# A change to a kernel

A Trainium2 kernel in raw Bass for eight cores. Each change is traced through the code before it is run; then its result is given, and at the end why.

## The inputs

From the reference program:

~~~python
kernel_name = 'mk_seq_postln_d1_jaxref_2048_57afba'
def setup_inputs(seed: int = 0):
    np.random.seed(seed)
    _w = jnp.asarray
    def _L0_attn_setup():
        import jax, jax.numpy as jnp
        import numpy as np
        B, SQ, H = (2, 2048, 2048)
        NH = 16
        HN = H // NH
        key = jax.random.key(seed)
        ks = jax.random.split(key, 6)
        query = jax.random.normal(ks[0], (B, SQ, H), dtype=jnp.float32)
        k_in = jax.random.normal(ks[1], (B, SQ, H), dtype=jnp.float32)
        v_in = jax.random.normal(ks[2], (B, SQ, H), dtype=jnp.float32)
        Wqkv = jax.random.normal(ks[3], (3 * H, H), dtype=jnp.float32) * (1.0 / np.sqrt(H))
        Wproj = jax.random.normal(ks[4], (H, H), dtype=jnp.float32) * (1.0 / np.sqrt(H))
        bproj = jnp.zeros((H,), dtype=jnp.float32)
        return {'query': query, 'key': k_in, 'value': v_in, 'Wqkv': Wqkv, 'Wproj': Wproj, 'bproj': bproj}
    _L0_attn_in = _L0_attn_setup()
    def _L0_ffn_setup():
        import jax, jax.numpy as jnp
        import numpy as np
        _FP4_LUT = jnp.array([0.0, 0.5, 1.0, 1.5, 2.0, 3.0, 4.0, 6.0, -0.0, -0.5, -1.0, -1.5, -2.0, -3.0, -4.0, -6.0], dtype=jnp.float32)
        GROUP_SIZE = 128
        EPS = 1e-06
        def _dequant_fp4(packed_i32, scales_f16, group_size):
            out_f, in_p = packed_i32.shape
            w = packed_i32.astype(jnp.uint32)
            shifts = jnp.arange(8, dtype=jnp.uint32) * 4
            nib = w[:, :, None] >> shifts & jnp.uint32(15)
            vals = _FP4_LUT[nib.astype(jnp.int32)].reshape(out_f, in_p * 8)
            s = scales_f16.astype(jnp.float32).T
            s_full = jnp.repeat(s, group_size, axis=1)
            return vals * s_full
        key = jax.random.key(seed)
        k1, k2, k3, k4, k5 = jax.random.split(key, 5)
        B, S, H, I = (4, 2048, 2048, 5632)
        x = jax.random.normal(k1, (B, S, H), dtype=jnp.float32)
        gate_up_packed = jax.random.randint(k2, (2 * I, H // 8), 0, 2147483647, dtype=jnp.int32)
        gate_up_scales = jax.random.uniform(k3, (H // GROUP_SIZE, 2 * I), dtype=jnp.float32).astype(jnp.float16)
        down_packed = jax.random.randint(k4, (H, I // 8), 0, 2147483647, dtype=jnp.int32)
        down_scales = jax.random.uniform(k5, (I // GROUP_SIZE, H), dtype=jnp.float32).astype(jnp.float16)
        return {'x': x, 'gate_up_packed': gate_up_packed, 'gate_up_scales': gate_up_scales, 'down_packed': down_packed, 'down_scales': down_scales}
    _L0_ffn_in = _L0_ffn_setup()
    _d = {
        "L0_attn_query": _L0_attn_in["query"],
        "L0_attn_key": _L0_attn_in["key"],
        "L0_attn_value": _L0_attn_in["value"],
        "L0_attn_Wqkv": _L0_attn_in["Wqkv"],
        "L0_attn_Wproj": _L0_attn_in["Wproj"],
        "L0_attn_bproj": _L0_attn_in["bproj"],
        "L0_ffn_gate_up_packed": _L0_ffn_in["gate_up_packed"],
        "L0_ffn_gate_up_scales": _L0_ffn_in["gate_up_scales"],
        "L0_ffn_down_packed": _L0_ffn_in["down_packed"],
        "L0_ffn_down_scales": _L0_ffn_in["down_scales"],
    }
    _x0 = _d["L0_attn_query"]
    _d["L0_attn_query"] = jax.random.normal(jax.random.fold_in(jax.random.key(seed), 1), (4, 4096, 2048), dtype=_x0.dtype)
    del _x0
    return _d
~~~

## The kernel

This version passes the check below. Parts that the changes do not touch are left out, as marked.

~~~python
import collections
import math
import numpy as np
import concourse.bass as bass
import concourse.mybir as mybir
from concourse.bass_utils import run_bass_kernel_spmd
F32 = mybir.dt.float32
F16 = mybir.dt.float16
BF16 = mybir.dt.bfloat16
I32 = mybir.dt.int32
U16 = mybir.dt.uint16
AF = mybir.ActivationFunctionType
AX = mybir.AxisListType
ALU = mybir.AluOpType
B, SQ, H, NH, HN, I = 4, 4096, 2048, 16, 128, 5632
TOK = SQ // 2
HC = H // 128
NORM = 1.0 / math.sqrt(HN)
SLOTS = 8
STEPS = 128
CHUNKS = 8
GROUPS = 40
GROUP_UNITS = 32
STEP_UNITS = 10
QBLOCKS = STEPS // 16
# ... lines 26 to 33 stand in the diff
PAIR_BANKS = (0, 2, 6, 4)
def group_offset(ch):
    return 6 * ch if ch <= 4 else 24 + 4 * (ch - 4)
def group_kinds(ch):
    return ("K0", "K1", "V0", "V1", "Q0", "Q1") if ch < 4 else ("K0", "K1", "V0", "V1")
def step_of(n):
    s, i = divmod(n, STEPS)
# ... lines 41 to 46 stand in the diff
def groups_done(n):
    if n < 0:
        return GROUPS
    s, i = divmod(n, STEPS)
# ... lines 51 to 53 left out
def weights_stored(u):
    return 16 * sum(1 if v < GU_OPS else 2 for v in range(u % 2, u + 1, 2))
# ... lines 56 to 58 left out
def res_slot(r):
    return 3 if r == TILES - 1 else r % 3
def down_base(ch, oc):
    return (ch * 4 + oc) * 14
# ... lines 63 to 76 stand in the diff
def pool_sems(nc, tag):
    return {**{n: nc.alloc_semaphore(tag + n) for n in POOL_ONE},
            **{n: several(nc, tag + n, k) for n, k in POOL_SEVERAL.items()}}
# ... lines 80 to 85 left out
class Mem:
    def __init__(self, nc):
        def dram(name, shape, dt, kind="Internal"):
            return nc.dram_tensor(name, shape, dt, kind=kind).ap()
        ein = "ExternalInput"
        self.d_x = dram("xc", [B, CHUNKS, 128, HC, 512], F32, ein)
        self.d_xrows = dram("xrows", [TOK, H], F32, ein)
# ... lines 93 to 99 stand in the diff
        self.d_dsc = dram("dsc", [2 * DN_UT, 128, 1024], F16, ein)
        self.d_out = dram("out", [TOK, H], F32, "ExternalOutput")
        self.d_ctx = dram("ctx_scr", [TOK, H], BF16)
        self.d_wgu = dram("wgu_scr", [GU_OPS, 128, 4096], BF16)
# ... lines 104 to 114 stand in the diff
        self.statY = [at(c0 + 544 + 96 * j, f"statY{j}", [128, 4, 6], F32) for j in range(4)]
        self.aggY = [at(c0 + 928 + 32 * j, f"aggY{j}", [128, 2], F32) for j in range(4)]
        self.msY = [at(c0 + 1056 + 32 * j, f"msY{j}", [128, 2], F32) for j in range(4)]
        self.rmsY = [at(c0 + 1184 + 32 * j, f"rmsY{j}", [128, 1], F32) for j in range(4)]
        self.aggF = [at(c0 + 1312 + 32 * j, f"aggF{j}", [128, 2], F32) for j in range(4)]
        self.rstdF = [at(c0 + 1440 + 32 * j, f"rstdF{j}", [128, 1], F32) for j in range(4)]
        r1 = 18112
# ... lines 122 to 129 stand in the diff
        r3 = r2 + 41088
        r4 = r3 + 41088
        r5 = r4 + 32768
        self.K = [at(r, f"K{j}", [128, 2, SQ], BF16) for j, r in enumerate((r2, r3))]
        self.V = [at(r + 16384, f"V{j}", [128, 32, 2, 129], BF16) for j, r in enumerate((r2, r3))]
        self.Q = [at(r + 32896, f"Q{j}", [128, 2, TOK], BF16) for j, r in enumerate((r2, r3))]
        self.xr = [at(r2 + 8192 * j, f"xr{j}", [128, H], F32) for j in range(2)]
        self.r1 = at(r2 + 16384, "r1", [128, H], F32)
        self.h1f = [at(r2 + 24576 + 8192 * j, f"h1f{j}", [128, H], F32) for j in range(2)]
        self.y = [at(r2 + 8192 * j, f"y{j}", [128, H], F32) for j in range(4)]
        self.wgu = [at(r3 + 8192 * j, f"wgu{j}", [128, 4, 4, 256], BF16) for j in range(WGU_RING)]
        self.pk = [at(r4 + 2048 * j, f"pk{j}", [128, 512], I32) for j in range(2)]
        self.sc = [at(r4 + 4096 + 2048 * j, f"sc{j}", [128, 1024], F16) for j in range(2)]
# ... lines 143 to 149 stand in the diff
        self.res = [at(r2 + 32768, "res0", [128, H], F32),
                    at(r3 + 32768, "res1", [128, H], F32),
                    at(r4 + 16384, "res2", [128, H], F32),
# ... lines 153 to 159 left out
        self.rcpx = at(r5 + 11648, "rcpx", [128, 4], F32)
        self.okb = at(r5 + 11680, "okb", [128, 1], BF16)
        self.flag = at(r5 + 11712, "flag", [128, 1], I32)
# ... lines 163 to 169 stand in the diff
        self.epsF = at(r5 + 10336, "epsF", [128, 1], F32)
        def psum(name, cols):
            return nc.alloc_psum_tensor(name, [128, cols], F32)
# ... lines 173 to 175 left out
    def bank(self, b):
        t, o = ((self.pS[0], b) if b < 2 else (self.pS[1], b - 2) if b < 4
                else (self.pC, b - 4) if b < 6 else (self.pJ[b - 6], 0))
        return t[:, o * 512:(o + 1) * 512]
    def weights(self, u):
        return self.bits[u % 2][:].bitcast(BF16)
def pe_projections(t, S, M, s):
    pair = s % 2
    for ch in range(CHUNKS):
        gc = s * CHUNKS + ch
        x = M.x[gc % 2]
        for k, kind in enumerate(group_kinds(ch)):
            g = s * GROUPS + group_offset(ch) + k
            out = M.bank(6 + g % 2)
            h = int(kind[1])
            if g >= 2:
                t.wait_ge(S.proj_evac, g - 1)
            if s == 0 and ch == 0 and kind == "V0":
                t.wait_ge(S.wv_in, 16)
            if s == 0 and ch == 0 and kind == "Q0":
                t.wait_ge(S.wq_in, 16)
            if s == 1 and ch == 0 and kind == "K0":
                t.wait_ge(S.w1_in, 48)
            if kind[0] == "V":
                for tt in range(2):
                    for hc in range(HC):
                        mm = t.matmul(out[:, tt * 256:(tt + 1) * 256],
                                      x[:, hc, (2 * h + tt) * 128:(2 * h + tt + 1) * 128],
                                      M.wq[:, pair, 1, hc, :],
                                      start=(hc == 0), stop=(hc == HC - 1), skip_group_check=True)
                        if tt == 1 and hc == HC - 1:
                            mm.then_inc(S.proj_done, 1)
                        yield 1
            else:
                part = 0 if kind[0] == "K" else 2
                for hc in range(HC):
                    if kind == "K0" and hc % 4 == 0:
                        t.wait_ge(S.x_in[(gc % 2) * 4 + hc // 4], 16 * (gc // 2 + 1))
                        if s == 0 and ch == 0:
                            t.wait_ge(S.wk_in[hc // 4], 16)
                    mm = t.matmul(out, M.wq[:, pair, part, hc, h * 128:(h + 1) * 128],
                                  x[:, hc, :], start=(hc == 0), stop=(hc == HC - 1))
                    if hc == HC - 1:
                        mm.then_inc(S.proj_done, 1)
# ... lines 220 to 225 stand in the diff
                i = ((2 * s + l) * 16 + qt) * 8 + kc
                if i >= 2:
                    t.wait_ge(S.max_read, i - 1)
# ... lines 229 to 233 left out
def pe_flag(t, S, M):
    t.wait_ge(S.ok_done, 1)
    t.matmul(M.bank(4)[:, 0:1], M.ones[:], M.okb[:], start=True, stop=True).then_inc(S.ok_sum, 1)
def pe_scores(t, S, M, n, exact):
    s, l, qc, p = step_of(n)
    if l == 0 and qc == 0 and p % 2 == 0:
        t.wait_ge(S.proj_evac, s * GROUPS + group_offset(p // 2 + 1))
    if n >= 2:
        t.wait_ge(S.exp_done, n - 1)
    for h in range(2):
        kt = 2 * p + h
        mm = t.matmul(M.pS[n % 2][:, h * 512:(h + 1) * 512],
                      M.K[s % 2][:, l, kt * 128:(kt + 1) * 128],
                      M.Q[s % 2][:, l, qc * 512:(qc + 1) * 512], start=True, stop=not exact)
        if exact:
            mm = t.matmul(M.pS[n % 2][:, h * 512:(h + 1) * 512], M.ones[0:3, :],
                          M.nrow[:, l, qc * 512:(qc + 1) * 512], start=False, stop=True)
    mm.then_inc(S.scores_done, 1)
def pe_context(t, S, M, n):
    s, l, qc, p = step_of(n)
    t.wait_ge(S.exp_done, n + 1)
    if n == 0:
        t.wait_ge(S.consts, 1)
    if p == 0 and n >= 16:
        t.wait_ge(S.ctx_evac, n // 16)
    for h in range(2):
        for qt in range(4):
            o = (qt // 2) * 512 + (qt % 2) * 129
            mm = t.matmul(M.pC[:, o:o + 129],
                          M.P[n % 3][:, h * 512 + qt * 128:h * 512 + (qt + 1) * 128],
                          M.V[s % 2][:, 2 * p + h, l, :],
                          start=(p == 0 and h == 0 and qt % 2 == 0),
# ... lines 266 to 315 stand in the diff
    if op == 0:
        t.wait_ge(S.h1t_in[ch % 2], 64 * (ch // 2 + 1))
    if op >= 4:
        t.wait_ge(S.h_done, kc - 3)
# ... lines 320 to 330 stand in the diff
                      start=(kt == 0), stop=(kt == HC - 1))
    mm.then_inc(S.gate_done, 1)
    for kt in range(HC):
        mm = t.matmul(M.bank(b + 1), w[:, kt % 4, kt // 4, 128:256], M.h1T[ch % 2][:, :, kt, :],
                      start=(kt == 0), stop=(kt == HC - 1))
    mm.then_inc(S.up_done, 1)
def pe_down(t, S, M, ch, oc):
    for ut in range(DN_UT):
        du = (ch * 4 + oc) * DN_UT + ut
        t.wait_ge(S.wd_in[du % WD_RING], 16 * (du // WD_RING + 1))
        if oc == 0:
            if ut == 0:
                t.wait_ge(S.h_done, GU_OPS * ch + 42)
            t.wait_ge(S.h_done, GU_OPS * ch + 4 * ut + 4)
# ... lines 345 to 348 left out
        for tt in range(4):
            for j in range(4):
                mm = t.matmul(M.bank((oc % 2) * 4 + tt),
# ... lines 352 to 354 left out
            if ut == DN_UT - 1 or tt == 3:
                mm.then_inc(S.down_done, 1)
def pe_down_last(t, S, M):
    first = (4 * FCH - 1) * DN_UT
    t.wait_ge(S.y_evac, 16 * (FCH - 1) + 8)
    for tt in range(4):
        for ut in range(DN_UT):
            du = first + ut
            if tt == 0 and ut < WD_RING:
                t.wait_ge(S.wd_in[du % WD_RING], 16 * (du // WD_RING + 1))
            elif tt == 0:
                t.wait_ge(S.wdx_in[ut - WD_RING], 16)
            w = M.wd[du % WD_RING] if ut < WD_RING else M.wdx[ut - WD_RING]
            for j in range(4):
                mm = t.matmul(M.bank(4 + tt), M.hffnT[:, 4 * ut + j, tt * 128:(tt + 1) * 128],
                              w[:, j, :], start=(ut == 0 and j == 0),
                              stop=(ut == DN_UT - 1 and j == 3))
        mm.then_inc(S.down_done, 1)
def pe_program(t, S, M, exact):
    for _ in pe_projections(t, S, M, 0):
        pass
    for s in range(SLOTS):
        if exact:
            pe_row_max(t, S, M, s)
        if exact or s == 0:
# ... lines 380 to 414 stand in the diff
def act_proj_evac(a, S, M, g):
    s, k = divmod(g, GROUPS)
    ch = 0
# ... lines 418 to 422 left out
    if s >= 2 and k == 0:
        a.wait_ge(S.pv_done, (s - 1) * STEPS)
    bank = M.bank(6 + g % 2)
    if kind[0] == "V":
        kt = 4 * ch + 2 * h
        out = M.V[s % 2][:, kt:kt + 2, :, 0:128]
        bank = bank.rearrange("p (t l d) -> p t l d", t=2, l=2)
    else:
        out = (M.K if kind[0] == "K" else M.Q)[s % 2][:, h, ch * 512:(ch + 1) * 512]
    a.copy(out=out, in_=bank).then_inc(S.proj_evac, 1)
def act_exp(a, S, M, n):
    a.wait_ge(S.scores_done, n + 1)
    if n >= 3:
# ... lines 436 to 460 stand in the diff
        a.wait_ge(S.h_done, kc - 1)
    a.activation(out=M.sg[kc % 2][:], in_=M.bank(PAIR_BANKS[kc % 4]), func=AF.Silu, bias=0.0,
                 scale=2.0 ** 14).then_inc(S.silu_done, 1)
def act_y_evac(a, S, M, ch, oc):
    for tt in range(4):
        last = ch == FCH - 1 and oc == 3
# ... lines 467 to 472 stand in the diff
    a.wait_ge(S.consts, 1)
    g = 0
# ... lines 475 to 500 stand in the diff
    v.wait_ge(S.pk_in[u % 2], 32 * (u // 2 + 1))
    if u >= 2:
        v.wait_ge(S.wt_stored[u % 2], weights_stored(u - 2))
    pk = M.pk[u % 2][:]
    bits = M.bits[u % 2]
    for j in range(4):
# ... lines 507 to 510 left out
        mm = v.tensor_scalar(out=M.sgn[:, j * 512:(j + 1) * 512], in0=pk,
                             scalar1=12 - 4 * j, scalar2=0x80008000 - (1 << 32),
                             op0=ALU.logical_shift_left, op1=ALU.bitwise_and)
    mm.then_inc(S.deq_part, 1)
# ... lines 515 to 522 left out
def dve_ctx_evac(v, S, M, c):
    v.wait_ge(S.pv_done, 16 * (c + 1))
    ctx = M.pC[:].rearrange("p (b k) -> p b k", b=2)[:, :, 0:258]
    ctx = ctx.rearrange("p b (t d) -> p b t d", t=2)
    v.reciprocal(out=M.rcp[:, c], in_=ctx[:, :, :, 128]).then_inc(S.rcp_done, 1)
    if c >= 2:
        v.wait_ge(S.ctx_stored[c % 2], 16 * (c // 2))
    v.wait_ge(S.rcp_done, c + 1)
    v.tensor_tensor(out=M.ctxg[c % 2][:].rearrange("p (b t) d -> p b t d", b=2),
                    in0=ctx[:, :, :, 0:128],
                    in1=M.rcp[:, c].unsqueeze(3).to_broadcast([128, 2, 2, 128]),
                    op=ALU.mult).then_inc(S.ctx_evac, 1)
def dve_row_max(v, S, M, s):
    if s >= 1:
        v.wait_ge(S.nrow_out, 96 * s)
    for l in range(2):
        for qt in range(16):
            i = (2 * s + l) * 16 + qt
            q = M.nmq[:, l, qt, :]
            if i >= 1:
                v.wait_ge(S.nm_done, i)
            for kc in range(8):
                v.wait_ge(S.max_scores, 8 * i + kc + 1)
                v.tensor_reduce(out=M.mx[:, kc:kc + 1], in_=M.bank(6 + (8 * i + kc) % 2),
                                axis=AX.X, op=ALU.max).then_inc(S.max_read, 1)
            v.wait_ge(S.max_read, 8 * i + 8)
            v.tensor_reduce(out=M.nm[:, 0:1], in_=M.mx[:], axis=AX.X, op=ALU.max,
                            negate=True).then_inc(S.max_step, 1)
            v.wait_ge(S.max_step, 5 * i + 1)
            v.tensor_copy(out=q[:, 0:1], in_=M.nm[:, 0:1]).then_inc(S.max_step, 1)
            v.wait_ge(S.max_step, 5 * i + 2)
            v.tensor_tensor(out=M.nm[:, 1:2], in0=M.nm[:, 0:1], in1=q[:, 0:1],
                            op=ALU.subtract).then_inc(S.max_step, 1)
            v.wait_ge(S.max_step, 5 * i + 3)
            v.tensor_copy(out=q[:, 1:2], in_=M.nm[:, 1:2]).then_inc(S.max_step, 1)
            v.wait_ge(S.max_step, 5 * i + 4)
            v.tensor_tensor(out=M.nm[:, 2:3], in0=M.nm[:, 1:2], in1=q[:, 1:2],
                            op=ALU.subtract).then_inc(S.max_step, 1)
            v.wait_ge(S.max_step, 5 * i + 5)
            v.tensor_copy(out=q[:, 2:3], in_=M.nm[:, 2:3]).then_inc(S.nm_done, 1)
def dve_check(v, S, M):
    rcp = M.rcp[:].rearrange("p c a b -> p (c a b)")
    v.wait_ge(S.rcp_done, SLOTS * QBLOCKS)
    v.tensor_reduce(out=M.rcpx[:, 0:1], in_=rcp, axis=AX.X, op=ALU.max).then_inc(S.ok_part, 1)
    v.tensor_reduce(out=M.rcpx[:, 1:2], in_=rcp, axis=AX.X, op=ALU.min).then_inc(S.ok_part, 1)
    v.wait_ge(S.ok_part, 2)
    v.tensor_scalar(out=M.rcpx[:, 2:3], in0=M.rcpx[:, 0:1], scalar1=1e20, scalar2=None,
                    op0=ALU.is_le).then_inc(S.ok_part, 1)
# ... lines 571 to 590 stand in the diff
        v.wait_ge(S.h1_stored[tile % 2], 16 * (tile // 2))
        v.wait_ge(S.h1b_done, tile - 1)
    v.wait_ge(S.b_rstd, tile + 1)
    v.tensor_scalar(out=M.h1f[tile % 2][:], in0=M.r1[:], scalar1=M.aggB[tile % 2][:, 0:1],
                    scalar2=M.rstdB[tile % 2][:], op0=ALU.subtract,
                    op1=ALU.mult).then_inc(S.h1_done, 1)
def dve_h(v, S, M, kc):
    v.wait_ge(S.silu_done, kc + 1)
    v.wait_ge(S.up_done, kc + 1)
    v.tensor_tensor(out=M.hffnT[:, kc % GU_OPS, :], in0=M.sg[kc % 2][:],
                    in1=M.bank(PAIR_BANKS[kc % 4] + 1), op=ALU.mult).then_inc(S.h_done, 1)
def dve_y_stats(v, S, M, ch, oc):
    if ch >= 1 and oc == 0:
        v.wait_ge(S.f_var, 4 * ch)
    for tt in range(4):
        v.wait_ge(S.y_evac, 16 * ch + 4 * oc + tt + 1)
        bn = v.bn_stats(out=M.statY[tt][:, oc, :], in_=M.y[tt][:, oc * 512:(oc + 1) * 512])
    if oc == 3:
        bn.then_inc(S.y_stat, 1)
def dve_finish(v, S, M, ch):
# ... lines 611 to 613 left out
    for tt in range(4):
# ... lines 615 to 624 left out
    for tt in range(5):
        r = 4 * ch + tt
        if tt < 4:
# ... lines 628 to 634 left out
            for oc in range(4):
                bn = v.bn_stats(out=M.statY[tt][:, oc, :],
# ... lines 637 to 649 left out
def dve_finish_last(v, S, M):
    for tt in range(4):
# ... lines 652 to 654 left out
        v.bn_stats(out=M.statY[tt][:, 3, :],
                   in_=M.y[tt][:, 1536:2048]).then_inc(S.y_stat, 1)
# ... lines 657 to 664 left out
        v.tensor_tensor(out=M.msY[tt][:, 1:2], in0=M.msY[tt][:, 0:1], in1=M.aggY[tt][:, 1:2],
                        op=ALU.add).then_inc(S.y_ms, 1)
        v.wait_ge(S.y_rms, r + 1)
        v.wait_ge(S.res_in[res_slot(r)], 16 if r == TILES - 1 else 16 * (r // 3 + 1))
        v.scalar_tensor_tensor(out=buf[:], in0=M.y[tt][:], scalar=M.rmsY[tt][:], in1=buf[:],
                               op0=ALU.mult, op1=ALU.add).then_inc(S.f_part, 1)
        v.wait_ge(S.f_part, 2 * r + 1)
        for oc in range(4):
            bn = v.bn_stats(out=M.statY[tt][:, oc, :], in_=buf[:, oc * 512:(oc + 1) * 512])
        bn.then_inc(S.f_part, 1)
# ... lines 675 to 678 left out
        for half in range(2):
            cols = slice(1024 * half, 1024 * (half + 1))
# ... lines 681 to 684 left out
                out.then_inc(S.out_done, 1)
def dve_program(v, S, M, exact):
    for j in range(2):
# ... lines 688 to 704 stand in the diff
    finish = iter(())
    for ch in range(FCH):
        for op in range(GU_OPS):
            dve_h(v, S, M, ch * GU_OPS + op)
            next(finish, None)
        for oc in range(4 if ch + 1 < FCH else 3):
# ... lines 711 to 714 left out
def pool_x(g, S, M, gc, q):
    if gc >= 2 and q == 0:
        s, ch = divmod(gc - 2, CHUNKS)
        g.wait_ge(S.proj_done, s * GROUPS + group_offset(ch + 1))
    w, ch = divmod(gc, CHUNKS)
    w //= 2
    g.dma_start(out=M.x[gc % 2][:, 4 * q:4 * q + 4, :],
                in_=M.d_x[w, ch, :, 4 * q:4 * q + 4, :]).then_inc(S.x_in[(gc % 2) * 4 + q], 16)
def pool_bias(g, S, M, tile):
    g.wait_ge(S.xr_in[tile % 2], 16 * (tile // 2 + 1))
    g.tensor_tensor(out=M.xr[tile % 2][:], in0=M.xr[tile % 2][:], in1=M.bias[:],
                    op=ALU.add).then_inc(S.xrb_done, 1)
def pool_rstd_b(g, S, M, tile):
    g.wait_ge(S.b_var, tile + 1)
    if tile >= 2:
        g.wait_ge(S.h1_done, tile - 1)
    if tile >= 1:
        g.wait_ge(S.b_rstd, tile)
    g.tensor_scalar(out=M.epsB[:], in0=M.aggB[tile % 2][:, 1:2], scalar1=1e-5, scalar2=None,
                    op0=ALU.add).then_inc(S.b_eps, 1)
# ... lines 735 to 748 left out
def pool_rstd_f(g, S, M, r):
# ... lines 750 to 754 left out
    g.tensor_scalar(out=M.epsF[:], in0=M.aggF[r % 4][:, 1:2], scalar1=1e-5, scalar2=None,
                    op0=ALU.add).then_inc(S.f_eps, 1)
# ... lines 757 to 759 left out
def pool_res_load(g, S, M, r):
    if r == TILES - 1:
        g.wait_ge(S.up_done, FCH * GU_OPS - 3)
    elif r >= 3:
        g.wait_ge(S.out_stored[r % 3], 16 * (r // 3))
    g.dma_start(out=M.res[res_slot(r)][:],
                in_=M.d_h1[r * 128:(r + 1) * 128, :]).then_inc(S.res_in[res_slot(r)], 16)
def pool_out_store(g, S, M, r):
    g.wait_ge(S.out_done, r + 1)
    g.dma_start(out=M.d_out[r * 128:(r + 1) * 128, :],
                in_=M.res[r % 3][:]).then_inc(S.out_stored[r % 3], 16)
    if r + 3 < TILES - 1:
        pool_res_load(g, S, M, r + 3)
def pool_program(g, S, M, exact):
    for q in range(4):
        g.dma_start(out=M.wq[:, 0, 0, 4 * q:4 * q + 4, :],
                    in_=M.d_wqkv[0, 0, :, 4 * q:4 * q + 4, :]).then_inc(S.wk_in[q], 16)
        pool_x(g, S, M, 0, q)
    g.dma_start(out=M.wq[:, 0, 1, :, :], in_=M.d_wqkv[0, 1]).then_inc(S.wv_in, 16)
    g.dma_start(out=M.wq[:, 0, 2, :, :], in_=M.d_wqkv[0, 2]).then_inc(S.wq_in, 16)
    for gc in range(1, SLOTS * CHUNKS):
        for q in range(4):
            pool_x(g, S, M, gc, q)
# ... lines 783 to 802 stand in the diff
        g.wait_ge(S.h1_stored[j], 16 * (TILES // 2))
    g.wait_ge(S.h1b_done, TILES)
    for r in range(3):
        pool_res_load(g, S, M, r)
    for ch in range(FCH - 1):
        for tt in range(4):
            pool_rms(g, S, M, 4 * ch + tt)
        for tt in range(5):
# ... lines 811 to 822 left out
    g.wait_ge(S.out_done, TILES + 1)
    g.dma_start(out=M.d_out[r * 128:(r + 1) * 128, 1024:2048],
                in_=M.res[3][:, 1024:2048]).then_inc(S.out_stored[3], 16)
    for r in range(TILES - 4, TILES - 1):
        g.wait_ge(S.out_stored[r % 3], 16 * (r // 3 + 1))
    g.wait_ge(S.out_stored[3], 16)
# ... lines 829 to 835 left out
def sp_weights(y, S, M, u):
    y.wait_ge(S.deq_done, u + 1)
    if u < GU_OPS:
        y.dma_start(out=M.d_wgu[u], in_=M.weights(u)).then_inc(S.wt_stored[u % 2], 16)
    else:
        ut, half = divmod(u - GU_OPS, 2)
        w = M.weights(u).rearrange("p (j k) -> p j k", j=4)
        for oo in range(2):
            y.dma_start(out=M.d_wdn[2 * half + oo, ut],
                        in_=w[:, :, oo * 512:(oo + 1) * 512]).then_inc(S.wt_stored[u % 2], 16)
    if u + 2 < DEQ_UNITS:
        sp_codes(y, S, M, u + 2)
def sp_ctx_store(y, S, M, c):
    s, l, qc, _ = step_of(16 * c)
    n2 = head_column(s, l)
    y.wait_ge(S.ctx_evac, c + 1)
    y.dma_start(out=M.d_ctx[qc * 512:(qc + 1) * 512, n2 * 128:(n2 + 1) * 128]
                .rearrange("(q p) d -> p q d", p=128),
                in_=M.ctxg[c % 2][:]).then_inc(S.ctx_stored[c % 2], 16)
def sp_row_max(y, S, M, s):
    y.wait_ge(S.nm_done, 32 * (s + 1))
    for part in range(3):
        for l in range(2):
            y.dma_start(out=M.d_nrow[part, l].rearrange("(t p) -> p t", p=128),
                        in_=M.nmq[:, l, :, part],
                        allow_slow_non_contiguous=True).then_inc(S.nrow_out, 16)
    y.wait_ge(S.nrow_out, 96 * (s + 1))
    if s >= 1:
        y.wait_ge(S.exp_done, STEPS * s)
    y.dma_start(out=M.nrow[:], in_=M.d_nrow).then_inc(S.nrow_in, 16)
# ... lines 866 to 893 stand in the diff
    y.dma_start(out=M.wgu[kc % WGU_RING][:].rearrange("p j u o -> p (j u o)"),
                in_=M.d_wgu[kc % GU_OPS]).then_inc(S.wgu_in[kc % WGU_RING], 16)
def sp_wd_load(y, S, M, du):
    if du >= WD_RING:
        oc, ut = divmod(du - WD_RING, DN_UT)
        y.wait_ge(S.down_done, 14 * oc + (ut + 1 if ut < DN_UT - 1 else 14))
    elif du == 0:
        y.wait_ge(S.oc_done, 4 * TILES)
    oc, ut = divmod(du % (4 * DN_UT), DN_UT)
    y.dma_start(out=M.wd[du % WD_RING][:], in_=M.d_wdn[oc, ut]).then_inc(S.wd_in[du % WD_RING], 16)
def sp_program(y, S, M, exact):
    if not exact:
# ... lines 906 to 944 stand in the diff
            if kc < FCH * GU_OPS:
                sp_wgu_load(y, S, M, kc)
            if op == 10 and ch + 1 < FCH:
# ... lines 948 to 951 left out
            if op == 34 and ch == FCH - 1:
                y.wait_ge(S.up_done, (FCH - 1) * GU_OPS)
                for j in range(2):
                    y.dma_start(out=M.wdx[j][:],
                                in_=M.d_wdn[3, WD_RING + j]).then_inc(S.wdx_in[j], 16)
# ... lines 957 to 961 left out
    y.wait_ge(S.out_done, TILES)
# ... lines 963 to 972 left out
    M = Mem(nc)
    S, S2, clear = make_sems(nc)
# ... lines 975 to 1015 left out
def host_inputs(inputs):
# ... lines 1017 to 1031 left out
    gss = spread_scales(gus).transpose(2, 0, 1)
    gsc = gate_up(gss.reshape(2, 11, 128, 4, 4, 128))
    def down(rows):
        return np.ascontiguousarray(rows.transpose(2, 0, 3, 1).reshape(2 * DN_UT, 128, 1024))
# ... lines 1036 to 1042 stand in the diff
        heads = wqkv[a::4]
        wc = heads.reshape(2, 2, 3, 128, HC, 128)[:, :, [1, 2, 0]].transpose(0, 2, 5, 4, 1, 3)
        in_maps.append({
            "xc": x_half[half],
            "xrows": np.ascontiguousarray(x[a, half * TOK:(half + 1) * TOK, :]),
# ... lines 1048 to 1054 stand in the diff
            "dsc": dsc,
        })
    return in_maps
# ... lines 1058 to 1066 left out
~~~

## The check

Each version is built for the chip and then run in the instruction-level simulator with its race detector on. The run must end, and the outputs must be finite and agree with the reference within bounds. A version can fail by a data race, a semaphore race, a deadlock, NaN or inf, wrong values, a read of memory that it has not written, or a refusal by the build. The simulator fills memory that was never written with NaN and refuses most reads of bytes that still belong to an earlier tile.

## Change 1, to the kernel above

~~~diff
--- before.py
+++ after.py
@@ -26,8 +26,10 @@
 GU_OPS = I // 128
 DN_UT = I // 512
 DEQ_UNITS = GU_OPS + 2 * DN_UT
-DEQ_TWICE = DEQ_UNITS - 7 * QBLOCKS
+DEQ_TWICE = 13
 TILES = TOK // 128
+OC_FIRST = 38
+CTXT_RING = 4
 FCH = 4
 WGU_RING = 4
 WD_RING = 9
@@ -41,6 +43,8 @@
     if s < SLOTS - 1:
         return s, i // 64, (i // 16) % 4, i % 16
     return s, (i // 16) % 2, i // 32, i % 16
+def oc_groups_done(i):
+    return max(0, STEP_UNITS * (i + 1 - OC_FIRST) // GROUP_UNITS)
 def head_column(s, l):
     w, p = divmod(s, 2)
     return w * 4 + 2 * p + l
@@ -63,14 +67,13 @@
 ONE = """
     consts proj_done proj_evac scores_done exp_done pv_done rcp_done ctx_evac deq_part deq_done
     max_scores max_read max_step nm_done nrow_out nrow_in ok_part ok_done ok_sum flag_done
-    xrb_done t_done t_evac oc_done oc_evac b_stat b_var b_eps b_rstd h1_done h1b_done ht_done ht_evac
+    xrb_done oc_done oc_evac b_stat b_var b_eps b_rstd h1_done h1b_done
     gate_done up_done silu_done h_done down_done y_evac y_stat y_ms y_eps y_rms f_part f_var f_eps
     f_rstd out_done out_half
 """.split()
-SEVERAL = {"ctx_stored": 2, "pk_in": 2, "wt_stored": 2, "ctxt_in": 2, "xr_in": 2, "h1_stored": 2,
-           "ht_stored": 2, "h1t_in": 2, "wgu_in": WGU_RING, "wd_in": WD_RING, "wdx_in": 2}
-POOL_ONE = "ident_in bias_in wv_in wq_in w1_in".split()
-POOL_SEVERAL = {"x_in": 8, "wk_in": 4, "wp_in": 4, "res_in": 4, "out_stored": 4}
+SEVERAL = {"ctx_stored": 2, "pk_in": 2, "wt_stored": 2, "ctxt_in": CTXT_RING, "xr_in": 2, "h1b_stored": 2, "h1t_in": 2, "wgu_in": WGU_RING, "wd_in": WD_RING, "wdx_in": 2}
+POOL_ONE = "bias_in wv_in wq_in w1_in".split()
+POOL_SEVERAL = {"x_in": 8, "wk_in": 4, "wp_in": 4, "h1_stored": 2, "res_in": 4, "out_stored": 4}
 Sems = collections.namedtuple("Sems", [*ONE, *SEVERAL, *POOL_ONE, *POOL_SEVERAL])
 def several(nc, name, k):
     return tuple(nc.alloc_semaphore(f"{name}{j}") for j in range(k))
@@ -93,7 +96,6 @@
         self.d_wqkv = dram("wqkvc", [2, 3, 128, HC, 256], F32, ein)
         self.d_wp = dram("wpc", [4, 128, HC, 512], F32, ein)
         self.d_bias = dram("bproj", [1, H], F32, ein)
-        self.d_ident = dram("ident", [128, 128], F32, ein)
         self.d_gpk = dram("gpk", [GU_OPS, 128, 1024], U16, ein)
         self.d_gsc = dram("gsc", [GU_OPS, 128, 1024], F16, ein)
         self.d_dpk = dram("dpk", [2 * DN_UT, 128, 1024], U16, ein)
@@ -104,11 +106,10 @@
         self.d_wdn = dram("wdn_scr", [4, DN_UT, 128, 4, 512], BF16)
         self.d_nrow = dram("nrow_scr", [3, 2, TOK], BF16)
         self.d_h1 = dram("h1_scr", [TOK, H], F32)
-        self.d_h1T = dram("h1T_scr", [TILES, 128, H], BF16)
+        self.d_h1b = dram("h1b_scr", [TOK, H], BF16)
         def at(offset, name, shape, dt):
             return nc.alloc_sbuf_tensor_at(name, shape, dt, offset=offset)
         c0 = 16512
-        self.ident = at(c0, "ident_bf", [128, 128], BF16)
         self.statB = at(c0 + 320, "statB", [128, 4, 6], F32)
         self.aggB = [at(c0 + 416 + 32 * j, f"aggB{j}", [128, 2], F32) for j in range(2)]
         self.rstdB = [at(c0 + 480 + 32 * j, f"rstdB{j}", [128, 1], F32) for j in range(2)]
@@ -122,8 +123,8 @@
         self.wq = at(r1, "wq", [128, 2, 3, HC, 256], BF16)
         self.x = [at(r1 + 49152 + 16384 * j, f"x{j}", [128, HC, 512], BF16) for j in range(2)]
         self.wp = at(r1, "wp", [128, HC, H], BF16)
-        self.ctx_t = [at(r1 + 65536 + 4096 * j, f"ctx_t{j}", [128, H], BF16) for j in range(2)]
-        self.ctxT = [at(r1 + 73728 + 4096 * j, f"ctxT{j}", [128, HC, 128], BF16) for j in range(2)]
+        self.ctxT = [at(r1 + 65536 + 4096 * j, f"ctxT{j}", [128, HC, 128], BF16)
+                     for j in range(CTXT_RING)]
         self.hffnT = at(r1, "hffnT", [128, GU_OPS, 512], BF16)
         self.wd = [at(r1 + 45056 + 4096 * j, f"wd{j}", [128, 4, 512], BF16) for j in range(WD_RING)]
         r2 = r1 + 81920
@@ -143,7 +144,6 @@
         self.bits = [at(r4 + 8192 + 8192 * j, f"bits{j}", [128, 2048], I32) for j in range(2)]
         self.sgn = at(r4 + 24576, "sgn", [128, 2048], I32)
         self.h1b = [at(r4 + 4096 * j, f"h1b{j}", [128, H], BF16) for j in range(2)]
-        self.hTst = [at(r4 + 8192 + 4096 * j, f"hTst{j}", [128, HC, 128], BF16) for j in range(2)]
         self.bias = at(r4 + 16384, "bias", [128, H], F32)
         self.h1T = [at(r4 + 24576, "h1T0", [128, 4, HC, 128], BF16),
                     at(r4, "h1T1", [128, 4, HC, 128], BF16)]
@@ -163,7 +163,7 @@
         self.mx = at(r5 + 11744, "mx", [128, 8], F32)
         self.nm = at(r5 + 11776, "nm", [128, 4], F32)
         self.nmq = at(r5 + 11808, "nmq", [128, 2, 16, 3], BF16)
-        self.nrow = at(r4, "nrow", [3, 2, TOK], BF16)
+        self.nrow = at(r4 + 8192, "nrow", [3, 2, TOK], BF16)
         self.powB = at(r5 + 10240, "powB", [128, 1], F32)
         self.epsB = at(r5 + 10272, "epsB", [128, 1], F32)
         self.epsY = at(r5 + 10304, "epsY", [128, 1], F32)
@@ -220,6 +220,7 @@
                     yield 2
 def pe_row_max(t, S, M, s):
     t.wait_ge(S.proj_evac, GROUPS * (s + 1))
+    t.wait_ge(S.consts, 1)
     for l in range(2):
         for qt in range(16):
             for kc in range(8):
@@ -266,50 +267,25 @@
                           stop=(p == 15 and h == 1),
                           skip_group_check=True)
     mm.then_inc(S.pv_done, 1)
-def pe_ctx_transpose(t, S, M, tile):
-    t.wait_ge(S.ctxt_in[tile % 2], 16 * (tile // 2 + 1))
-    if tile == 0:
-        t.wait_ge(S.ident_in, 16)
-    for b in range(2):
-        if tile == 0:
-            t.wait_ge(S.proj_evac, SLOTS * GROUPS)
-        else:
-            t.wait_ge(S.t_evac, 2 * (tile - 1) + b + 1)
-        out = M.bank(6 + b).bitcast(BF16)
-        for g in range(8):
-            mm = t.transpose(out[:, g * 128:(g + 1) * 128],
-                             M.ctx_t[tile % 2][:, (b * 8 + g) * 128:(b * 8 + g + 1) * 128],
-                             M.ident[:])
-        mm.then_inc(S.t_done, 1)
-def pe_out_proj(t, S, M, tile, oc):
-    if tile == 0:
-        t.wait_ge(S.wp_in[oc], 16)
-        t.wait_ge(S.exp_done, SLOTS * STEPS)
-    else:
-        t.wait_ge(S.oc_evac, 4 * (tile - 1) + oc + 1)
-    if oc == 0:
-        t.wait_ge(S.t_evac, 2 * tile + 2)
-    for hc in range(HC):
-        mm = t.matmul(M.bank(oc), M.ctxT[tile % 2][:, hc, :],
-                      M.wp[:, hc, oc * 512:(oc + 1) * 512],
-                      start=(hc == 0), stop=(hc == HC - 1))
-    mm.then_inc(S.oc_done, 1)
-def pe_h1_transpose(t, S, M, tile, exact):
-    t.wait_ge(S.h1b_done, tile + 1)
-    if tile == 0 and not exact:
-        t.wait_ge(S.flag_done, 1)
-    for b in range(2):
-        if tile == 0:
-            t.wait_ge(S.ctx_evac, SLOTS * QBLOCKS)
-        else:
-            t.wait_ge(S.ht_evac, 2 * (tile - 1) + b + 1)
-        out = M.bank(4 + b).bitcast(BF16)
-        for g in range(8):
-            ut, j = divmod(b * 8 + g, 4)
-            mm = t.transpose(out[:, g * 128:(g + 1) * 128],
-                             M.h1b[tile % 2][:, 512 * ut + j:512 * (ut + 1):4], M.ident[:])
-        mm.then_inc(S.ht_done, 1)
-def pe_gate_up(t, S, M, ch, op):
+def pe_out_proj(t, S, M):
+    for tile in range(TILES):
+        t.wait_ge(S.ctxt_in[tile % CTXT_RING], 16 * (tile // CTXT_RING + 1))
+        for oc in range(4):
+            q = 4 * tile + oc
+            if q < 2:
+                t.wait_ge(S.proj_evac, SLOTS * GROUPS)
+            else:
+                t.wait_ge(S.oc_evac, q - 1)
+            if tile == 0:
+                t.wait_ge(S.wp_in[oc], 16)
+            for hc in range(HC):
+                mm = t.matmul(M.bank(6 + q % 2), M.ctxT[tile % CTXT_RING][:, hc, :],
+                              M.wp[:, hc, oc * 512:(oc + 1) * 512],
+                              start=(hc == 0), stop=(hc == HC - 1))
+                if hc == HC - 1:
+                    mm.then_inc(S.oc_done, 1)
+                yield 2
+def pe_gate_up(t, S, M, ch, op, exact):
     kc = ch * GU_OPS + op
     b = PAIR_BANKS[kc % 4]
     t.wait_ge(S.wgu_in[kc % WGU_RING], 16 * (kc // WGU_RING + 1))
@@ -320,11 +296,13 @@
     elif ch >= 1:
         t.wait_ge(S.y_evac, 16 * (ch - 1) + (12 if op < 2 else 16))
     elif op == 0:
+        t.wait_ge(S.exp_done, SLOTS * STEPS)
+    elif op == 2:
         t.wait_ge(S.oc_evac, 4 * TILES)
-    elif op == 2:
-        t.wait_ge(S.t_evac, 2 * TILES)
     elif op == 3:
-        t.wait_ge(S.ht_evac, 2 * TILES)
+        t.wait_ge(S.ctx_evac, SLOTS * QBLOCKS)
+        if not exact:
+            t.wait_ge(S.flag_done, 1)
     w = M.wgu[kc % WGU_RING]
     for kt in range(HC):
         mm = t.matmul(M.bank(b), w[:, kt % 4, kt // 4, 0:128], M.h1T[ch % 2][:, :, kt, :],
@@ -380,35 +358,22 @@
             pe_scores(t, S, M, s * STEPS, exact)
             pe_scores(t, S, M, s * STEPS + 1, exact)
         ahead = (s + 1) * STEPS if exact else SLOTS * STEPS
-        proj = pe_projections(t, S, M, s + 1) if s + 1 < SLOTS else iter(())
+        last = s == SLOTS - 1
+        fill = pe_out_proj(t, S, M) if last else pe_projections(t, S, M, s + 1)
         spent = 0
         for i in range(STEPS):
             n = s * STEPS + i
             if n + 2 < ahead:
                 pe_scores(t, S, M, n + 2, exact)
-            while spent < STEP_UNITS * (i + 1):
-                cost = next(proj, None)
-                if cost is None:
-                    break
-                spent += cost
+            while spent < STEP_UNITS * (i + 1 - (OC_FIRST if last else 0)):
+                spent += next(fill)
             pe_context(t, S, M, n)
-    pe_ctx_transpose(t, S, M, 0)
-    for tile in range(TILES):
-        pe_out_proj(t, S, M, tile, 0)
-        pe_out_proj(t, S, M, tile, 1)
-        if tile == 0 and not exact:
+    for k, _ in enumerate(fill):
+        if k == 31 and not exact:
             pe_flag(t, S, M)
-        if tile + 1 < TILES:
-            pe_ctx_transpose(t, S, M, tile + 1)
-        pe_out_proj(t, S, M, tile, 2)
-        pe_out_proj(t, S, M, tile, 3)
-        if tile >= 1:
-            pe_h1_transpose(t, S, M, tile - 1, exact)
     for ch in range(FCH):
         for op in range(GU_OPS):
-            pe_gate_up(t, S, M, ch, op)
-            if ch == 0 and op == 1:
-                pe_h1_transpose(t, S, M, TILES - 1, exact)
+            pe_gate_up(t, S, M, ch, op, exact)
         for oc in range(4 if ch + 1 < FCH else 3):
             pe_down(t, S, M, ch, oc)
     pe_down_last(t, S, M)
@@ -436,25 +401,16 @@
         a.wait_ge(S.pv_done, n - 2)
     a.activation(out=M.P[n % 3][:], in_=M.pS[n % 2][:], func=AF.Exp, bias=0.0,
                  scale=NORM).then_inc(S.exp_done, 1)
-def act_ctx_transposed(a, S, M, tile):
-    for b in range(2):
-        a.wait_ge(S.t_done, 2 * tile + b + 1)
-        a.copy(out=M.ctxT[tile % 2][:, b * 8:(b + 1) * 8, :],
-               in_=M.bank(6 + b).bitcast(BF16).rearrange("p (g o) -> p g o", o=128)
-               ).then_inc(S.t_evac, 1)
 def act_h1_cast(a, S, M, tile):
     a.wait_ge(S.h1_done, tile + 1)
     if tile >= 2:
-        a.wait_ge(S.ht_done, 2 * (tile - 1))
-    a.copy(out=M.h1b[tile % 2][:], in_=M.h1f[tile % 2][:]).then_inc(S.h1b_done, 1)
-def act_h1_transposed(a, S, M, tile):
-    if tile >= 2:
-        a.wait_ge(S.ht_stored[tile % 2], 16 * (tile // 2))
-    for b in range(2):
-        a.wait_ge(S.ht_done, 2 * tile + b + 1)
-        a.copy(out=M.hTst[tile % 2][:, b * 8:(b + 1) * 8, :],
-               in_=M.bank(4 + b).bitcast(BF16).rearrange("p (g o) -> p g o", o=128)
-               ).then_inc(S.ht_evac, 1)
+        a.wait_ge(S.h1b_stored[tile % 2], 16 * (tile // 2))
+    a.copy(out=M.h1b[tile % 2][:].rearrange("t (u j p) -> t u j p", u=4, j=4),
+           in_=M.h1f[tile % 2][:].rearrange("t (u p j) -> t u j p", u=4, j=4)
+           ).then_inc(S.h1b_done, 1)
+    a.wait_ge(S.h1b_done, tile + 1)
+    a.dma_start(out=M.d_h1b[tile * 128:(tile + 1) * 128, :],
+                in_=M.h1b[tile % 2][:]).then_inc(S.h1b_stored[tile % 2], 16)
 def act_silu(a, S, M, kc):
     a.wait_ge(S.gate_done, kc + 1)
     if kc >= 2:
@@ -467,6 +423,8 @@
         a.wait_ge(S.down_done, down_base(ch, oc) + (1 if last else DN_UT) + tt)
         if oc == 0 and ch >= 1:
             a.wait_ge(S.f_part, 8 * (ch - 1) + 2 * tt + 1)
+        if oc == 0 and ch == 0 and tt == 3:
+            a.wait_ge(S.h1_stored[0], 16 * (TILES // 2))
         a.copy(out=M.y[tt][:, oc * 512:(oc + 1) * 512],
                in_=M.bank((oc % 2) * 4 + tt)).then_inc(S.y_evac, 1)
 def act_program(a, S, M, exact):
@@ -475,26 +433,22 @@
     while g < GROUPS:
         act_proj_evac(a, S, M, g)
         g += 1
+    tile = 0
     for n in range(SLOTS * STEPS):
         act_exp(a, S, M, n)
         last = n % STEPS == STEPS - 1
         while g < groups_done(n if exact and last else n - 1):
             act_proj_evac(a, S, M, g)
             g += 1
-    act_ctx_transposed(a, S, M, 0)
-    for tile in range(TILES):
-        if tile >= 1:
-            act_h1_cast(a, S, M, tile - 1)
-        if tile + 1 < TILES:
-            act_ctx_transposed(a, S, M, tile + 1)
-        if tile >= 1:
-            act_h1_transposed(a, S, M, tile - 1)
-    act_h1_cast(a, S, M, TILES - 1)
+        if n >= (SLOTS - 1) * STEPS and 4 * (tile + 1) <= oc_groups_done(n % STEPS - 5):
+            act_h1_cast(a, S, M, tile)
+            tile += 1
+    while tile < TILES:
+        act_h1_cast(a, S, M, tile)
+        tile += 1
     for ch in range(FCH):
         for op in range(GU_OPS):
             act_silu(a, S, M, ch * GU_OPS + op)
-            if ch == 0 and op == 1:
-                act_h1_transposed(a, S, M, TILES - 1)
         for oc in range(4):
             act_y_evac(a, S, M, ch, oc)
 def dve_dequant(v, S, M, u):
@@ -571,20 +525,22 @@
     v.wait_ge(S.ok_part, 3)
     v.tensor_scalar(out=M.okb[:], in0=M.rcpx[:, 1:2], scalar1=1e-20, scalar2=M.rcpx[:, 2:3],
                     op0=ALU.is_ge, op1=ALU.mult).then_inc(S.ok_done, 1)
-def dve_post_norm(v, S, M, tile):
-    v.wait_ge(S.xrb_done, tile + 1)
-    if tile >= 1:
-        v.wait_ge(S.b_var, tile)
-        v.wait_ge(S.h1_done, tile)
-    for oc in range(4):
-        cols = slice(oc * 512, (oc + 1) * 512)
-        v.wait_ge(S.oc_done, 4 * tile + oc + 1)
-        v.tensor_tensor(out=M.r1[:, cols], in0=M.bank(oc), in1=M.xr[tile % 2][:, cols],
-                        op=ALU.add).then_inc(S.oc_evac, 1)
-        v.wait_ge(S.oc_evac, 4 * tile + oc + 1)
-        bn = v.bn_stats(out=M.statB[:, oc, :], in_=M.r1[:, cols])
-    bn.then_inc(S.b_stat, 1)
-    v.wait_ge(S.b_stat, tile + 1)
+def dve_post_norm(v, S, M, q):
+    tile, oc = divmod(q, 4)
+    if oc == 0:
+        v.wait_ge(S.xrb_done, tile + 1)
+        if tile >= 1:
+            v.wait_ge(S.b_var, tile)
+            v.wait_ge(S.h1_done, tile)
+    cols = slice(oc * 512, (oc + 1) * 512)
+    v.wait_ge(S.oc_done, q + 1)
+    v.tensor_tensor(out=M.r1[:, cols], in0=M.bank(6 + q % 2), in1=M.xr[tile % 2][:, cols],
+                    op=ALU.add).then_inc(S.oc_evac, 1)
+    v.wait_ge(S.oc_evac, q + 1)
+    v.bn_stats(out=M.statB[:, oc, :], in_=M.r1[:, cols]).then_inc(S.b_stat, 1)
+    if oc < 3:
+        return
+    v.wait_ge(S.b_stat, q + 1)
     v.bn_aggr(out=M.aggB[tile % 2][:],
               in_=M.statB[:].rearrange("p a b -> p (a b)")).then_inc(S.b_var, 1)
     if tile >= 2:
@@ -688,17 +644,29 @@
         v.memset(M.V[j][:, :, :, 128:129], 1.0)
     v.memset(M.ones[:], 1.0)
     v.memset(M.powB[:], -0.5).then_inc(S.consts, 1)
-    for c in range(SLOTS * QBLOCKS):
+    for c in range(SLOTS * QBLOCKS - QBLOCKS):
         if exact and c % QBLOCKS == 0:
             dve_row_max(v, S, M, c // QBLOCKS)
         dve_ctx_evac(v, S, M, c)
         for u in () if exact else dequant_units(c):
             dve_dequant(v, S, M, u)
+    if exact:
+        dve_row_max(v, S, M, SLOTS - 1)
+    q = 0
+    for i in range(STEPS):
+        if i % 16 == 15:
+            dve_ctx_evac(v, S, M, (SLOTS - 1) * QBLOCKS + i // 16)
+        while q < oc_groups_done(i):
+            dve_post_norm(v, S, M, q)
+            q += 1
     if not exact:
         dve_check(v, S, M)
-    for tile in range(TILES):
-        dve_post_norm(v, S, M, tile)
-        if tile == 0 and not exact:
+    flagged = exact
+    while q < 4 * TILES:
+        dve_post_norm(v, S, M, q)
+        q += 1
+        if q % 4 == 0 and not flagged:
+            flagged = True
             v.wait_ge(S.ok_sum, 1)
             v.tensor_scalar(out=M.flag[:], in0=M.bank(4)[:, 0:1], scalar1=127.5, scalar2=None,
                             op0=ALU.is_lt).then_inc(S.flag_done, 1)
@@ -783,20 +751,21 @@
         if 2 <= gc <= 4:
             g.dma_start(out=M.wq[:, 1, gc - 2, :, :],
                         in_=M.d_wqkv[1, gc - 2]).then_inc(S.w1_in, 16)
-        if gc == CHUNKS:
-            g.dma_start(out=M.ident[:], in_=M.d_ident).then_inc(S.ident_in, 16)
+    for j in () if exact else range(2):
+        g.wait_ge(S.wt_stored[j], weights_stored(DEQ_UNITS - 2 + j))
+    g.dma_start(out=M.bias[:], in_=M.d_bias.to_broadcast([128, H])).then_inc(S.bias_in, 16)
     g.wait_ge(S.proj_done, SLOTS * GROUPS)
     for oc in range(4):
         g.dma_start(out=M.wp[:, :, oc * 512:(oc + 1) * 512],
                     in_=M.d_wp[oc]).then_inc(S.wp_in[oc], 16)
-    for j in () if exact else range(2):
-        g.wait_ge(S.wt_stored[j], weights_stored(DEQ_UNITS - 2 + j))
-    g.dma_start(out=M.bias[:], in_=M.d_bias.to_broadcast([128, H])).then_inc(S.bias_in, 16)
     g.wait_ge(S.bias_in, 16)
     pool_bias(g, S, M, 0)
     pool_bias(g, S, M, 1)
     for tile in range(TILES):
         pool_rstd_b(g, S, M, tile)
+        g.wait_ge(S.h1_done, tile + 1)
+        g.dma_start(out=M.d_h1[tile * 128:(tile + 1) * 128, :],
+                    in_=M.h1f[tile % 2][:]).then_inc(S.h1_stored[tile % 2], 16)
         if tile + 2 < TILES:
             pool_bias(g, S, M, tile + 2)
     for j in range(2):
@@ -866,28 +835,26 @@
 def sp_ctx_load(y, S, M, tile):
     for j in range(2):
         y.wait_ge(S.ctx_stored[j], 16 * (29 + tile // 4))
-    if tile >= 2:
-        y.wait_ge(S.t_done, 2 * (tile - 1))
-    y.dma_start(out=M.ctx_t[tile % 2][:],
-                in_=M.d_ctx[tile * 128:(tile + 1) * 128, :]).then_inc(S.ctxt_in[tile % 2], 16)
+    if tile >= CTXT_RING:
+        y.wait_ge(S.oc_done, 4 * (tile - CTXT_RING + 1))
+    y.dma_start_transpose(out=M.ctxT[tile % CTXT_RING][:],
+                          in_=M.d_ctx[tile * 128:(tile + 1) * 128, :]
+                          ).then_inc(S.ctxt_in[tile % CTXT_RING], 16)
 def sp_xr_load(y, S, M, tile):
     if tile >= 2:
         y.wait_ge(S.oc_evac, 4 * (tile - 1))
     y.dma_start(out=M.xr[tile % 2][:],
                 in_=M.d_xrows[tile * 128:(tile + 1) * 128, :]).then_inc(S.xr_in[tile % 2], 16)
-def sp_h1t_store(y, S, M, tile):
-    y.wait_ge(S.ht_evac, 2 * tile + 2)
-    y.dma_start(out=M.d_h1T[tile],
-                in_=M.hTst[tile % 2][:].rearrange("p k t -> p (k t)")
-                ).then_inc(S.ht_stored[tile % 2], 16)
 def sp_h1t_load(y, S, M, ch):
     if ch >= 2:
         y.wait_ge(S.up_done, GU_OPS * (ch - 1))
     for j in range(2):
-        y.wait_ge(S.ht_stored[j], 32 if ch == 0 else 16 * (TILES // 2))
+        y.wait_ge(S.h1b_stored[j], 32 if ch == 0 else 16 * (TILES // 2))
     for tt in range(4):
-        y.dma_start(out=M.h1T[ch % 2][:, tt, :, :].rearrange("p k t -> p (k t)"),
-                    in_=M.d_h1T[4 * ch + tt]).then_inc(S.h1t_in[ch % 2], 16)
+        tile = 4 * ch + tt
+        y.dma_start_transpose(out=M.h1T[ch % 2][:, tt, :, :],
+                              in_=M.d_h1b[tile * 128:(tile + 1) * 128, :]
+                              ).then_inc(S.h1t_in[ch % 2], 16)
 def sp_wgu_load(y, S, M, kc):
     if kc >= WGU_RING:
         y.wait_ge(S.up_done, kc - WGU_RING + 1)
@@ -906,39 +873,45 @@
         y.wait_ge(S.proj_done, group_offset(7))
         sp_codes(y, S, M, 0)
         sp_codes(y, S, M, 1)
-    for c in range(SLOTS * QBLOCKS):
+    for c in range(SLOTS * QBLOCKS - QBLOCKS):
         if exact and c % QBLOCKS == 0:
             sp_row_max(y, S, M, c // QBLOCKS)
         sp_ctx_store(y, S, M, c)
         for u in () if exact else dequant_units(c):
             sp_weights(y, S, M, u)
-        if c == 58:
-            y.wait_ge(S.pv_done, 7 * STEPS)
-            sp_xr_load(y, S, M, 0)
-            sp_xr_load(y, S, M, 1)
-        if c == 60:
+    if exact:
+        sp_row_max(y, S, M, SLOTS - 1)
+    y.wait_ge(S.pv_done, (SLOTS - 1) * STEPS)
+    sp_xr_load(y, S, M, 0)
+    sp_xr_load(y, S, M, 1)
+    xr = ctxt = 0
+    for i in range(STEPS):
+        if i % 16 == 15:
+            sp_ctx_store(y, S, M, (SLOTS - 1) * QBLOCKS + i // 16)
+        if i == OC_FIRST - 3:
             y.wait_ge(S.proj_done, SLOTS * GROUPS)
-            sp_ctx_load(y, S, M, 0)
-            sp_ctx_load(y, S, M, 1)
+            while ctxt < CTXT_RING:
+                sp_ctx_load(y, S, M, ctxt)
+                ctxt += 1
+        if 4 * (xr + 1) <= oc_groups_done(i - 2):
+            sp_xr_load(y, S, M, xr + 2)
+            xr += 1
+        while ctxt - CTXT_RING < xr and 32 * (ctxt // 4 + 1) <= i:
+            sp_ctx_load(y, S, M, ctxt)
+            ctxt += 1
     y.wait_ge(S.pv_done, SLOTS * STEPS)
     for kc in range(WGU_RING):
         sp_wgu_load(y, S, M, kc)
-    sp_ctx_load(y, S, M, 2)
-    for tile in range(TILES):
-        if tile + 3 < TILES:
-            sp_ctx_load(y, S, M, tile + 3)
-        if tile + 2 < TILES:
-            sp_xr_load(y, S, M, tile + 2)
-        y.wait_ge(S.h1_done, tile + 1)
-        y.dma_start(out=M.d_h1[tile * 128:(tile + 1) * 128, :],
-                    in_=M.h1f[tile % 2][:]).then_inc(S.h1_stored[tile % 2], 16)
-        if tile >= 1:
-            sp_h1t_store(y, S, M, tile - 1)
-        if tile == 6:
-            for j in range(2):
-                y.wait_ge(S.ctx_stored[j], 16 * (SLOTS * QBLOCKS // 2))
+    for j in range(2):
+        y.wait_ge(S.ctx_stored[j], 16 * (SLOTS * QBLOCKS // 2))
+    while xr + 2 < TILES:
+        if xr == TILES // 2:
             sp_h1t_load(y, S, M, 0)
-    sp_h1t_store(y, S, M, TILES - 1)
+        while ctxt < TILES and ctxt - CTXT_RING <= xr:
+            sp_ctx_load(y, S, M, ctxt)
+            ctxt += 1
+        sp_xr_load(y, S, M, xr + 2)
+        xr += 1
     for ch in range(FCH):
         for op in range(GU_OPS):
             kc = ch * GU_OPS + op + WGU_RING
@@ -1036,7 +1009,6 @@
     dpk = down(dnp.reshape(2, 1024, DN_UT, 128))
     dss = spread_scales(dns).transpose(2, 0, 1)
     dsc = down(dss.reshape(2, 1024, DN_UT, 128))
-    ident = np.eye(128, dtype=np.float32)
     in_maps = []
     for c in range(8):
         a, half = divmod(c, 2)
@@ -1048,7 +1020,6 @@
             "wqkvc": np.ascontiguousarray(wc.reshape(2, 3, 128, HC, 256)),
             "wpc": wpc,
             "bproj": bproj,
-            "ident": ident,
             "gpk": gpk,
             "gsc": gsc,
             "dpk": dpk,
~~~

### Trace

1. The hunks, in order.
   - Constants: `DEQ_TWICE` is 13 (was 66 - 56 = 10); `OC_FIRST` 38, `CTXT_RING` 4 and `oc_groups_done` are new.
   - Semaphores: the t_* and ht_* ones go, `h1b_stored` is new, `ctxt_in` has 4, `h1_stored` moves to Pool.
   - Memory: ident, ctx_t and hTst go; `ctxT` becomes a ring of 4; `d_h1b` replaces `d_h1T`; `nrow` moves to r4+8192.
   - PE: transposes go; out-projection becomes a generator on banks 6/7, run inside slot 7; gate/up waits change.
   - ACT: a permuting cast plus a DMA store, and a new wait before y[3].
   - DVE: post-norm per group q, interleaved in slot 7.
   - Pool: bias is loaded before wp, and Pool stores h1.
   - SP: DMA transposes, and a new schedule for slot 7.
   - Host: ident removed.

2. Dequantisation. The body of `dequant_units` is left out. Its name suggests two units for the first 13 calls, then one each: 26 + 40 = 66 by c=52, inside the new range of 56. The old range of 64 already ran past unit 65, so a bound must exist there. Nothing contradicts it.

3. Does the generator run dry at `spent += next(fill)`? A projection slot has 40 groups of 32 units, 1280 = 10*128, so the final `next` returns the last yield. Slot 7 reaches 10*90 = 900 units at 2 each: 450 of 1024 matmuls. No StopIteration.

4. Address reuse in r1. `ctxT` spans r1+65536..81920, exactly x[1]; wp spans r1..65536, over wq and x[0]. Both loads wait for `proj_done` >= 320. Later wd waits for `oc_done` 64, and hffnT is written after gate/up results that follow the projection on PE. Closed.

5. r2 in slot 7. Slot 7 uses K/V/Q[1] at r3; slot 6 used r2. xr loads wait for `pv_done` 896, the last use of slot 6. r1 and h1f follow `xrb_done`. Closed.

6. r4 and r5. h1b (r4..8192) covers pk and sc, while bias (r4+16384..24576) covers bits[1]. Pool waits for both final `wt_stored` values before loading bias, and h1 depends on bias. In the exact program nrow now occupies r4+8192..16384, touching neither h1b nor bias. h1T[0] reaches r5+8192; its load follows `pv_done` 1024 and every `ctx_stored`. h1T[1] over h1b waits for `h1b_stored` 128 on both.

7. Is the permutation preserved? The cast puts h1 column 512u+4p+j at 512u+128j+p. A transpose by 128-column groups gives group 4u+j, partition p. The old read was `512 * ut + j:512 * (ut + 1):4`, the same element. ctxT[p, hc, token] also matches the old layout. The cast is [128,4,4,128] with steps 512, 1, 4 on its source, an ordinary ACT pattern.

8. Is `dma_start_transpose` legal? Operands are bf16, 128 rows, with an SBUF destination at a 32-byte multiple, issued from SP. The Trainium skill (DMA: Bandwidth & Descriptors) allows this from HWDGE and warns of corruption between two transposing streams. All transposes here come from SP, one stream; ACT and Pool issue plain DMAs. No printed line creates a second one. The 3-D output form is a small uncertainty.

9. Can a ctx load start too early? For tile 0, 16*29 on each parity covers c=56 and c=57, which are qc=0 for both heads of slot 7. Tile 4 needs 30, c=58/59. DVE waits for the prior same-parity store before refilling ctxg, so a later increment cannot stand in. For h1b, tile 4's cast waits for `h1b_stored[0]` >= 32, so the load's wait for 32 means tiles 0 and 2.

10. PSUM. Group q writes bank 6+q%2 after `oc_evac` >= q-1, so group q-2 has left that bank. The first two wait for `proj_evac` 320. In exact mode row-max also uses banks 6/7; lines 229 to 233 are left out, but DVE does row-max before its first slot-7 ctx evacuation, which PE's context at step 16 awaits, ahead of step 38. Gate/up: op 0 waits for all exp reads (banks 0 to 3), op 2 for `oc_evac` 64 (6/7), op 3 for `ctx_evac` 64 and the flag (4/5). All covered.

11. Deadlock in early slot 7. SP loads tiles 0..3 at i=35, after stores 56 and 57. PE starts q=0 at i=38. Group 3 ends at step 50 (130 units), and DVE takes q=3 there. SP's xr(2) load comes at i=52, needing `oc_evac` 4. ACT casts tile 0 after exp 55, while PE has only needed exp 50 to finish step 50. DVE's tile-1 scale (q=7, i=63) needs Pool past bias(2), hence xr(2) from i=52. No loop.

12. Middle. PE first starts q=8 at step 63 and needs `oc_evac` 7; DVE takes q=6 at step 60, before the evacuation that waits for context 63. Tile 2's scale (i=76) needs xr(3), SP step 65, and `h1b_done` 1 from step 55. PE tile 4 starts at step 89; its ctxT load is at i=64. Tiles 5, 6 and 7 load at 65, 78 and 91, before steps 102, 114 and 127.

13. End. `oc_groups_done(127)` = 28; SP has xr=6 and ctxt=10. DVE does q=0..27, checks, does 28..31, then waits for `ok_sum`. PE flags after 450+32 = 482 matmuls, inside q=30, which needs `oc_evac` 29. DVE supplies that before waiting. `ok_done` comes before q=28. SP's h1T load at xr=8 waits only for h1b tiles 0..3; later ACT casts do not wait on it. Closed.

14. h1f reuse. DVE tile t waits for `h1_stored` and `h1b_done` t-1, covering the Pool DMA and ACT read of tile t-2. y[3] is h1f[0]: ACT now waits for `h1_stored[0]` 128. res0 is h1f[1]: Pool waits for both stores. statB and r1 are held by `b_var` and `h1_done`; `b_stat` is consistently q+1.

15. `h1b` reuse: ACT waits for the store two tiles back, and waits for its own `h1b_done` before the DMA. Every moved access has an ordering line.

16. Forecast: no fault follows from the printed lines. The riskiest new access is the SP transpose from `d_ctx` into the ctxT ring; `ctx_stored` 16*(29+tile//4) and `oc_done` 4*(tile-3) close it. Residual doubt lies with the transpose's operand form and the many interleaved waits. A pass is expected.

Verdict before the run: it passes the check (chance of passing: 80 in 100).

### Result

The version passed the check. It also gave the right result on a Trainium2 chip.

## Why change 1 passed

A near version failed with a data race:

~~~text
RaceCondition: Single-core race (core 0)
WRITE(y3_104) without proper synchronization with prior op READ(h1f0_99) that updates h1_stored0 to 128, but this WRITE only waited on h1_stored0 >= 112. The prior op is SDMA packets on SWDGE queue 0 (qPoolDynamic) engines 0,1,2,3,4,5,6,7,8,9,10,11,12,13,14,15 (#284 on engine 0).
Prior Instruction I-90392 :  PL DMACopy out=[dt.float32@h1_scr_set+3670016:[[2048, 128], [1, 2048]]] in=[dt.float32@h1f0_99_set:[[2048, 128], [1, 2048]]] queue=qPoolDynamic mode=Copy oob_is_err=True cce_op=AluOpType.bypass single_packet=False ant_dge_precooked=False  update:S[h1_stored0]+=16
[cut]
~~~

From that version to this one:

~~~diff
--- before.py
+++ after.py
@@ -424,4 +424,6 @@
         if oc == 0 and ch >= 1:
             a.wait_ge(S.f_part, 8 * (ch - 1) + 2 * tt + 1)
+        if oc == 0 and ch == 0 and tt == 3:
+            a.wait_ge(S.h1_stored[0], 16 * (TILES // 2))
         a.copy(out=M.y[tt][:, oc * 512:(oc + 1) * 512],
                in_=M.bank((oc % 2) * 4 + tt)).then_inc(S.y_evac, 1)
~~~

The riskiest place is `M.y[3]`. It sits at r2 + 24576, the same address as `h1f[0]`. This change moves the `d_h1` store from SP to Pool. The last even tile, 14, is read from `h1f[0]` by that store, which raises `h1_stored[0]` to 16 * 8 = 128.

Before `y[3]` is first written, the printed chain to ACT carries only DVE's tile-14 wait, `16 * (tile // 2)` = 112. Pool's own wait for 128 guards its residual loads and does not order ACT. The added ACT wait, `a.wait_ge(S.h1_stored[0], 16 * (TILES // 2))`, supplies 128 before `a.copy` writes `y[3]` at ch 0, oc 0, tt 3.

The near version lacks exactly those two lines. Its message names WRITE y3 against READ h1f0, "only waited on h1_stored0 >= 112". The offset 3670016 / 2048 is row 1792, which is tile 14.

In the earlier passing kernel the same copy had no such wait. Its store was on SP's queue, ahead of the `wd` loads PE awaits. Likely that protected it: the DMA skill page says that a later descriptor's completion in one queue of one engine means an earlier one has finished reading. Moving the store to Pool removes that.

The deciding rule comes from the message: the write needs proper synchronization with the DMA that reads its bytes, and here a wait for that DMA's increment gives it.

The trace in hindsight. Step 14 decided it: it identifies `y[3]` with `h1f[0]` and closes the access with 128, recounted as 16 * 8. Step 16 instead calls the SP transpose into the `ctxT` ring the riskiest access; its two waits do hold it.

The schedule numbers in steps 11 to 13 recount correctly: 28 groups by step 127, and 482 matmuls at the flag, inside q=30.

Step 2 rested on the left-out body of `dequant_units`, and step 10 partly on left-out row-max lines. The pass settles step 8's doubt about the 3-D transpose operand, and the chip run gave the right result too.

To carry over. When a store moves to another DMA queue, find every later writer of its source bytes, aliased names included, and check that each is ordered after the last store's completion, as by a wait for its full semaphore count. An order that came from sharing the old queue does not move with it.
